# A change to a kernel

A Trainium2 kernel in Tile. Each change is traced through the code before it is run; then its result is given, and at the end why.

## The inputs

From the reference program:

~~~python
kernel_name = 'mk_adaln_d1_jaxref_r4_04c994'
~~~

The reference program's inputs, by name, type and shape:

~~~text
L0_attn_hidden_states: float32 [4, 512, 512]
L0_attn_Wq: float32 [512, 384]
L0_attn_Wk: float32 [512, 384]
L0_attn_Wv: float32 [512, 768]
L0_attn_Wa: float32 [512, 6]
L0_attn_Wb: float32 [512, 6]
L0_attn_Wg: float32 [512, 768]
L0_attn_Wo: float32 [768, 512]
L0_attn_conv_wq: float32 [384, 4]
L0_attn_conv_wk: float32 [384, 4]
L0_attn_conv_wv: float32 [768, 4]
L0_attn_A_log: float32 [6]
L0_attn_dt_bias: float32 [6]
L0_attn_norm_weight: float32 [128]
L0_ffn_w_gate: float32 [2048, 512]
L0_ffn_w_up: float32 [2048, 512]
L0_ffn_w_down: float32 [512, 2048]
L0_c: float32 [4, 512]
L0_wmod: float32 [512, 3072]
~~~

## The kernel

This version passes the check below.

~~~python
from contextlib import ExitStack
import concourse.bass as bass
import concourse.tile as tile
from concourse import mybir
from concourse.masks import make_identity
from concourse._compat import with_exitstack
F32 = mybir.dt.float32
AF = mybir.ActivationFunctionType
ALU = mybir.AluOpType
AX = mybir.AxisListType
PSUM = bass.MemoryType.PSUM
DRAM = bass.MemoryType.DRAM
P = 128
B, T, D = 4, 512, 512
H, DK, DV = 6, 64, 128
FF = 2048
NT = T // P
C = 64
NC = T // C
S = 32
KD = D // P
NP = H // 2
NF = FF // P
NQ = 4
TAPS = 4
EPS = 1e-5
G_FLOOR = -1000.0
FAR = -30000.0
NEVER = -3.0e38
LATER = 4000
@with_exitstack
def adaln_block(
    ctx: ExitStack,
    tc: tile.TileContext,
    x: bass.AP,
    w_q: bass.AP,
    w_k: bass.AP,
    w_v: bass.AP,
    w_ab: bass.AP,
    w_g: bass.AP,
    w_o: bass.AP,
    conv_q: bass.AP,
    conv_k: bass.AP,
    conv_v: bass.AP,
    a_log: bass.AP,
    dt_bias: bass.AP,
    norm_weight: bass.AP,
    w_gate_t: bass.AP,
    w_up_t: bass.AP,
    w_down_t: bass.AP,
    c_t: bass.AP,
    w_mod: bass.AP,
    out: bass.AP,
):
    nc = tc.nc
    vec, act, pool, pe, sp = nc.vector, nc.scalar, nc.gpsimd, nc.tensor, nc.sync
    const = ctx.enter_context(tc.tile_pool(name="const", bufs=1))
    stat = ctx.enter_context(tc.tile_pool(name="stat", bufs=1))
    w1 = ctx.enter_context(tc.tile_pool(name="w1", bufs=1))
    stage_b = ExitStack()
    w2 = stage_b.enter_context(tc.tile_pool(name="w2", bufs=2, side="right"))
    dr = ctx.enter_context(tc.tile_pool(name="dr", bufs=1, space=DRAM))
    ps = ctx.enter_context(tc.tile_pool(name="ps", bufs=2, space=PSUM))
    stage_a = ExitStack()
    pa_ = stage_a.enter_context(tc.tile_pool(name="pa", bufs=2))
    def bank(tag, n, name):
        return ps.tile([P, 512], F32, tag=tag, bufs=n, name=name)
    def fill(name):
        return bank("fill", 3, name)
    scratch = ps.tile([P, 2, 2, 256], F32, tag="prep", bufs=1, name="scratch")
    turn = [0]
    def prep(n):
        turn[0] ^= 1
        return scratch[:, :, turn[0], :n]
    def seq(name):
        return bank("seq", 3, name)
    kd, qd, vd, sd, gd, xmid = ([] for _ in range(6))
    for b in range(B):
        kd.append(dr.tile([P, NP, T], F32, name=f"kd{b}"))
        qd.append(dr.tile([P, NP, T], F32, name=f"qd{b}"))
        vd.append(dr.tile([NT, P, H, DV], F32, name=f"vd{b}"))
        sd.append(dr.tile([NT, DV, H, P], F32, name=f"sd{b}"))
        gd.append(dr.tile([2, 2, H, NT, C + 1], F32, name=f"gd{b}"))
        xmid.append(dr.tile([T, D], F32, name=f"xmid{b}"))
    wsum = [dr.tile([NF // 2, P, 7, 2, P], F32, name=f"wsum{i}") for i in range(2)]
    gate_d = dr.tile([2, B, D], F32, name="gate_d")
    sc_t = const.tile([P, KD, S], F32, name="sc_t")
    pool.memset(sc_t, 0.0)
    c_in = const.tile([P, KD, B], F32, name="c_in")
    sp.dma_start(c_in, c_t.rearrange("(k p) b -> p k b", p=P))
    ident = const.tile([P, P], F32, name="ident")
    make_identity(nc, ident)
    fold = const.tile([P, S], F32, name="fold")
    pool.tensor_add(fold, ident[:, :S], ident[:, S : 2 * S])
    for k in range(2, P // S):
        pool.tensor_add(fold, fold, ident[:, k * S : (k + 1) * S])
    eps = const.tile([P, 1], F32, name="eps")
    pool.memset(eps, EPS)
    mod_t = const.tile([P, 4, KD, B], F32, name="mod_t")
    MOD = {0: 0, 1: 1, 3: 2, 4: 3}
    sel = const.tile([P, 2], F32, name="sel")
    pool.memset(sel, 0.0)
    pool.memset(sel[0:DK, 0:1], 1.0)
    pool.memset(sel[DK:P, 1:2], 1.0)
    upto = const.tile([P, P], F32, name="upto")
    pool.memset(upto, 0.0)
    pool.memset(upto[0:C, 0:C], 1.0)
    pool.memset(upto[C:P, C:P], 1.0)
    pool.affine_select(
        out=upto, in_=upto, pattern=[[1, P]], compare_op=ALU.is_ge, fill=0.0, base=0,
        channel_multiplier=-1,
    )
    far = const.tile([H, NT, 1], F32, name="far")
    pool.memset(far, FAR)
    start = const.tile([P, 2, NT, C + 1], F32, name="start")
    pool.memset(start, NEVER)
    for par in range(2):
        v = start[par * C : (par + 1) * C].rearrange("p u c i -> p (u c) i")[:, :, 1:]
        pool.memset(v, 0.0)
        pool.affine_select(
            out=v, in_=v, pattern=[[0, 2 * NT], [1, C]], compare_op=ALU.is_equal, fill=NEVER,
            base=0, channel_multiplier=-1,
        )
    sc, y8, nk, eq = [], [], [], []
    for b in range(B):
        sc.append(const.tile([P, H, NT], F32, name=f"sc{b}"))
        y8.append(const.tile([P, H, NC], F32, name=f"y8_{b}"))
        nk.append(const.tile([P, H, NT], F32, name=f"nk{b}"))
        eq.append(const.tile([P, H, NT], F32, name=f"eq{b}"))
        pool.memset(y8[b], 0.0)
    warm = const.tile([P, 1], F32, name="warm")
    act.activation(warm, eps, AF.Silu)
    act.activation(sc_t[:, :, :B], c_in, AF.Silu)
    last, steps = [], []
    def between(i):
        if i % 2 and steps:
            steps.pop(0)()
    def after(t):
        pool.tensor_copy(t, last[0][:1, :1])
    def modulation_load(j):
        early = j < 2
        wm = pa_.tile([P, KD, D], F32, tag="ht" if early else "wm", bufs=3 if early else 1, name=f"wm{j}")
        if not early:
            after(wm[:1, 0, :1])
        (act if early else sp).dma_start(
            wm, w_mod[:, j * D : (j + 1) * D].rearrange("(k p) f -> p k f", p=P)
        )
        return j, wm
    def modulation(j, wm):
        pm = fill(f"pm{j}")
        for k in range(KD):
            pe.matmul(pm[k * S : (k + 1) * S, :], sc_t[:, k, :], wm[:, k, :], start=True, stop=True)
        part = pa_.tile([P, D], F32, tag="acc", bufs=4, name=f"part{j}")
        vec.tensor_copy(part, pm)
        if j in MOD:
            pt = fill(f"pmt{j}")[:, : KD * B].rearrange("p (t b) -> p t b", b=B)
            for t in range(KD):
                pe.matmul(pt[:, t, :], part[:, t * P : (t + 1) * P], fold[:, :B], start=True, stop=True)
            vec.tensor_scalar_add(mod_t[:, MOD[j]], pt, 1.0 if j in (1, 4) else 0.0)
            return
        pg = fill(f"pmg{j}")[:B, :]
        pe.matmul(pg, fold[:, :B], part, start=True, stop=True)
        val = pa_.tile([P, D], F32, tag="acc", bufs=4, name=f"val{j}")[:B]
        vec.tensor_copy(val, pg)
        mag = pa_.tile([P, D], F32, tag="acc", bufs=4, name=f"mag{j}")[:B]
        vec.scalar_tensor_tensor(mag, val, -1.0, val, ALU.mult, ALU.max)
        vec.tensor_scalar(val, val, 0.0, 2.0, ALU.is_ge, ALU.mult)
        vec.tensor_scalar_add(val, val, -1.0)
        vec.scalar_tensor_tensor(mag, mag, 0.25, val, ALU.max, ALU.mult)
        pool.dma_start(gate_d[j // 3], mag)
    def weight(src, col, nm):
        t = pa_.tile([P, KD, P], F32, tag="w", bufs=4, name=f"w{nm}")
        sp.dma_start(t, src[:, col * P : (col + 1) * P].rearrange("(k p) f -> p k f", p=P))
        return t
    def load_x(b):
        ts = []
        if b == 2:
            room = w1.tile([P, NT, D], F32, tag="hf", bufs=2, name=f"xt{b}")
        for c in range(NT):
            if b == 2:
                t = room[:, c, :]
            else:
                t = pa_.tile([P, D], F32, tag="xt", bufs=4, name=f"xt{b}_{c}")
            (act if b else sp).dma_start(t, x[b, c * P : (c + 1) * P, :])
            ts.append(t)
        return ts
    for j in (1, 0):
        modulation(*modulation_load(j))
    first_w = weight(w_k, 0, "k0_0")
    xts = load_x(0)
    wab = const.tile([P, KD, S], F32, name="wab")
    pool.memset(wab, 0.0)
    sp.dma_start(wab[:, :, : 2 * H], w_ab.rearrange("(k p) f -> p k f", p=P))
    cw = {}
    for nm, src, n in (("k", conv_k, NP), ("q", conv_q, NP), ("v", conv_v, H)):
        cw[nm] = const.tile([P, n, TAPS], F32, name=f"conv_{nm}")
        sp.dma_start(cw[nm], src.rearrange("(n p) i -> p n i", p=P))
    neg_a = const.tile([P, H], F32, name="neg_a")
    sp.dma_start(neg_a, a_log.partition_broadcast(P))
    act.activation(neg_a, neg_a, AF.Exp)
    pool.tensor_scalar(neg_a, neg_a, -1.0, None, ALU.mult)
    dtb = const.tile([P, H], F32, name="dtb")
    sp.dma_start(dtb, dt_bias.partition_broadcast(P))
    nw = const.tile([P, 1], F32, name="nw")
    sp.dma_start(nw, norm_weight.rearrange("(p o) -> p o", o=1))
    for t in gd:
        for a in range(2):
            sp.dma_start(t[a, 0, :, :, 0:1], far)
    kc, qc, lm1, t11, t22, xs = ([] for _ in range(6))
    for i in range(2):
        kc.append(stat.tile([P, NP, 3, C], F32, name=f"kc{i}"))
        qc.append(stat.tile([P, NP, 3, C], F32, name=f"qc{i}"))
        for t in (kc[i], qc[i]):
            for lo in (0, C):
                pool.tensor_copy(
                    t[lo : lo + C, :, 1, :],
                    ident[lo : lo + C, None, lo : lo + C].broadcast_to([C, NP, C]),
                )
        lm1.append(stat.tile([P, H, 2, C], F32, name=f"lm1_{i}"))
        t11.append(stat.tile([P, H, S], F32, name=f"t11_{i}"))
        t22.append(stat.tile([P, H, S], F32, name=f"t22_{i}"))
        for t in (lm1[i], t11[i], t22[i]):
            pool.memset(t, 0.0)
        t = stat.tile([P, H, C], F32, name=f"xs{i}")
        pool.memset(t, 0.0)
        for par in range(2):
            rows = slice(par * C + S, par * C + C)
            pool.tensor_copy(t[rows, :, S:], ident[rows, None, rows].broadcast_to([S, H, S]))
        xs.append(t)
    def statistics(pool_, xt, mv):
        st = pool_.tile([P, vec.BN_STATS_DIM], F32, tag="st", bufs=2, name="st")
        vec.bn_stats(st, xt)
        vec.bn_aggr(mv, st)
    def normed_t(b, xts):
        ht = pa_.tile([P, KD, T], F32, tag="ht", bufs=3, name=f"ht{b}")
        mv = pa_.tile([P, NT, vec.BN_AGGR_DIM], F32, tag="mv", name=f"mv{b}")
        rstd = pa_.tile([P, NT], F32, tag="rstd", name=f"rstd{b}")
        for c in range(NT):
            statistics(pa_, xts[c], mv[:, c, :])
        act.activation(rstd, mv[:, :, 1], AF.Sqrt, bias=eps)
        vec.reciprocal(rstd, rstd)
        for c in range(NT):
            vec.tensor_scalar(
                xts[c], xts[c], mv[:, c, 0:1], rstd[:, c : c + 1], ALU.subtract, ALU.mult
            )
        for k in range(KD):
            pt = fill(f"pxt{b}_{k}")
            for c in range(NT):
                pe.transpose(pt[:, c * P : (c + 1) * P], xts[c][:, k * P : (k + 1) * P], ident)
            act.activation(
                ht[:, k, :], pt, AF.Identity,
                bias=mod_t[:, 0, k, b : b + 1], scale=mod_t[:, 1, k, b : b + 1],
            )
        return ht
    def decays(bs, hts):
        m = len(bs)
        n = f"{bs[0]}"
        pab = (seq if bs == [0] else fill)(f"pab{n}")
        if m == 1:
            rows = P
            for k in range(KD):
                pe.matmul(
                    pab[k * S : (k + 1) * S, :], wab[:, k, :], hts[bs[0]][:, k, :],
                    start=True, stop=True,
                )
        else:
            rows = m * S
            for k in range(KD):
                for i, b in enumerate(bs):
                    pe.matmul(
                        pab[i * S : (i + 1) * S, :], wab[:, k, :], hts[b][:, k, :],
                        start=(k == 0), stop=(k == KD - 1),
                    )
        ab = pa_.tile([P, T], F32, tag="acc", bufs=4, name=f"ab{n}")[:rows]
        act.copy(ab, pab[:rows])
        pat = (seq if bs == [0] else fill)(f"pat{n}")
        for c in range(NT):
            pe.matmul(
                pat[:, c * P : c * P + m * S], ab[:, c * P : (c + 1) * P],
                fold if m == 1 else ident[:rows, :rows], start=True, stop=True,
            )
        pv = pat.rearrange("p (c b h) -> p b c h", b=P // S, h=S)[:, :m]
        def small(nm):
            return pa_.tile([P, 3, H, NT], F32, tag=nm, bufs=1, name=f"{nm}{n}")[:, :m]
        z, e, t, t2, beta = (small(i) for i in ("z", "e", "t", "t2", "beta"))
        s = e
        gy = pa_.tile([P, 3, 2, H, NT], F32, tag="gy", bufs=1, name=f"gy{n}")[:, :m]
        for i in range(m):
            vec.tensor_tensor(
                z[:, i], pv[:, i, :, 0:H].rearrange("p c h -> p h c"),
                dtb[:, :, None].broadcast_to([P, H, NT]), ALU.add,
            )
        act.activation(beta, pv[:, :, :, H : 2 * H].rearrange("p b c h -> p b h c"), AF.Exp, scale=-1.0)
        flat = [v.rearrange("p b h c -> p (b h c)") for v in (z, e, t, t2, s, beta)]
        fz, fe, ft, ft2, fs, fb = flat
        vec.tensor_scalar_add(fb, fb, 1.0)
        vec.reciprocal(fb, fb)
        vec.scalar_tensor_tensor(fe, fz, -1.0, fz, ALU.mult, ALU.max)
        act.activation(fe, fe, AF.Exp, scale=-1.0)
        vec.tensor_scalar_add(ft, fe, 2.0)
        vec.reciprocal(ft, ft)
        vec.tensor_mul(ft, ft, fe)
        vec.tensor_mul(ft2, ft, ft)
        vec.tensor_scalar_mul(fs, ft2, 1.0 / 17.0)
        for q in (15.0, 13.0, 11.0, 9.0, 7.0, 5.0, 3.0):
            vec.scalar_tensor_tensor(fs, fs, 1.0 / q, ft2, ALU.add, ALU.mult)
        vec.scalar_tensor_tensor(fs, fs, 1.0, ft, ALU.add, ALU.mult)
        vec.tensor_scalar_max(fz, fz, 0.0)
        vec.scalar_tensor_tensor(fs, fs, 2.0, fz, ALU.mult, ALU.add)
        g, y = gy[:, :, 0], gy[:, :, 1]
        for i in range(m):
            vec.tensor_tensor(
                g[:, i], s[:, i], neg_a[:, :, None].broadcast_to([P, H, NT]), ALU.mult
            )
            vec.tensor_scalar_max(g[:, i], g[:, i], G_FLOOR)
        return beta, lambda: stored(bs, m, n, gy, g, y)
    def stored(bs, m, n, gy, g, y):
        pd = (seq if bs == [0] else fill)(f"pd{n}")
        hc = H * NT
        for i in range(m):
            pe.matmul(
                pd[:, i * hc : (i + 1) * hc], upto, g[:, i].rearrange("p h c -> p (h c)"),
                start=True, stop=True,
            )
        act.activation(
            y.rearrange("p b h c -> p b (h c)"), pd[:, : m * hc].rearrange("p (b c) -> p b c", b=m),
            AF.Exp,
        )
        for i, b in enumerate(bs):
            for par in range(2):
                r = slice(par * C, (par + 1) * C)
                pool.tensor_copy(y8[b][r, :, par::2], y[r, i])
            pgt = (seq if bs == [0] else fill)(f"pgt{b}")
            pe.transpose(pgt[: 2 * hc, :P], gy[:, i].rearrange("p a h c -> p (a h c)"), ident)
            gyt = pa_.tile([P, T], F32, tag="acc", bufs=4, name=f"gyt{b}")[: 2 * hc, :P]
            act.copy(gyt, pgt[: 2 * hc, :P])
            act.dma_start(
                gd[b].rearrange("a g h c i -> (g h c) a i")[:, :, 1:],
                gyt.rearrange("p (a i) -> p a i", a=2),
            )
    tails, pending = [], []
    def lagging(tail=None, lag=2):
        if tail is not None:
            tails.append(tail)
        while len(tails) > (lag if tail is not None else 0):
            tails.pop(0)()
    def projected(w, ht, nm):
        pp = fill(f"pp_{nm}")
        for k in range(KD):
            pe.matmul(pp, w[:, k, :], ht[:, k, :], start=(k == 0), stop=(k == KD - 1))
        return pp
    def conv_silu(w, taps, col, ht, nm):
        pp = projected(w, ht, nm)
        acc = pa_.tile([P, T], F32, tag="acc", bufs=4, name=f"acc_{nm}")
        last[:] = [acc]
        act.activation(acc, pp, AF.Copy, scale=taps[:, col, TAPS - 1 : TAPS])
        for i in range(1, TAPS):
            vec.scalar_tensor_tensor(
                acc[:, i:], pp[:, : T - i], taps[:, col, TAPS - 1 - i : TAPS - i], acc[:, i:],
                ALU.mult, ALU.add,
            )
        act.activation(acc, acc, AF.Silu)
        return acc
    def squares(t, dst, p, scale, nm):
        sq = pa_.tile([P, T], F32, tag="sq", bufs=1, name=f"sq_{nm}")
        act.activation(sq, t, AF.Square)
        pn = fill(f"pn_{nm}")
        pv = pn[:, : NT * 2].rearrange("p (c u) -> p c u", u=2)
        for c in range(NT):
            for par in range(2):
                ts = slice(c * P + par * C, c * P + (par + 1) * C)
                pe.matmul(pv[par * C : (par + 1) * C, c, :], sq[:, ts], sel, start=True, stop=True)
        vec.tensor_scalar(
            dst[:, 2 * p : 2 * p + 2, :], pv.rearrange("p c u -> p u c"), scale, None, ALU.mult
        )
    def keys(bs, hts):
        if bs == [0]:
            betas, store = decays(bs, hts)
        sk = {}
        for i, b in enumerate(bs):
            sk[b] = pa_.tile([P, H, NT], F32, tag=f"sk{i}", bufs=1, name=f"sk{b}")
        for p in range(NP):
            w = first_w if bs == [0] and p == 0 else weight(w_k, p, f"k{bs[0]}_{p}")
            for b in bs:
                n = f"k{b}_{p}"
                kt = conv_silu(w, cw["k"], p, hts[b], n)
                act.dma_start(kd[b][:, p, :], kt)
                lagging(lambda a=(kt, sk[b], p, 1.0, n): squares(*a))
            if p == 1 and bs != [0]:
                betas, store = decays(bs, hts)
            if p == (1 if bs == [0] else 2):
                store()
        def scalars():
            for i, b in enumerate(bs):
                act.activation(nk[b], sk[b], AF.Sqrt)
                pool.tensor_scalar(nk[b], nk[b], -1.0, None, ALU.mult)
                vec.reciprocal(sc[b], sk[b])
                vec.scalar_tensor_tensor(sc[b], sc[b], -1.0, betas[:, i], ALU.mult, ALU.mult)
        lagging(scalars)
    def queries(bs, hts):
        for p in range(NP):
            w = weight(w_q, p, f"q{bs[0]}_{p}")
            for b in bs:
                n = f"q{b}_{p}"
                qt = conv_silu(w, cw["q"], p, hts[b], n)
                act.dma_start(qd[b][:, p, :], qt)
                lagging(lambda a=(qt, eq[b], p, float(DK) * EPS, n): squares(*a))
    def values(bs, hts):
        for h in range(H):
            w = weight(w_v, h, f"v{bs[0]}_{h}")
            for b in bs:
                vt = conv_silu(w, cw["v"], h, hts[b], f"v{b}_{h}")
                lagging(lambda a=(b, h, vt): by_token(*a))
                between(h)
    def by_token(b, h, vt):
        pvt = fill(f"pvt{b}_{h}")
        for c in range(NT):
            pe.transpose(pvt[:, c * P : (c + 1) * P], vt[:, c * P : (c + 1) * P], ident)
        v = pa_.tile([P, NT, DV], F32, tag="v", bufs=2, name=f"v{b}_{h}")
        vec.tensor_tensor(
            v, pvt.rearrange("p (c v) -> p c v", c=NT),
            nk[b][:, h, :, None].broadcast_to([P, NT, DV]), ALU.mult,
        )
        sp.dma_start(vd[b][:, :, h, :].rearrange("c p v -> p c v"), v)
    def gates(bs, hts):
        for h in range(H):
            w = weight(w_g, h, f"g{bs[0]}_{h}")
            for b in bs:
                pg = projected(w, hts[b], f"g{b}_{h}")
                sg = pa_.tile([P, T], F32, tag="acc", bufs=4, name=f"sg{b}_{h}")
                act.activation(sg, pg, AF.Silu)
                act.dma_start(
                    sd[b][:, :, h, :].rearrange("c v i -> v c i"), sg.rearrange("p (c i) -> p c i", c=NT)
                )
                if tails:
                    tails.pop(0)()
                between(h)
    ex, at, td, ttd, hf = {}, {}, {}, {}, {}
    def triangles(b):
        n = H * NT * 4
        ad = dr.tile([n, S, S], F32, tag="ad", bufs=2, name=f"ad{b}")
        ec = w2.tile([P, H, NT, C + 1], F32, tag="ec", bufs=1, name=f"ec{b}")
        for par in range(2):
            sp.dma_start(
                ec[par * C : (par + 1) * C].rearrange("p h c i -> p (h c i)"),
                gd[b][par, 0].rearrange("h c i -> (h c i)").partition_broadcast(C),
            )
        kp = w1.tile([P, NP, T], F32, tag="kp", bufs=1, name=f"kp{b}")
        sp.dma_start(kp, kd[b])
        for p in range(NP):
            hs = slice(2 * p, 2 * p + 2)
            ef = ec[:, hs].rearrange("p u c i -> p (u c i)")
            vec.tensor_tensor_scan(
                ef, ef, start.rearrange("p u c i -> p (u c i)"), FAR, ALU.add, ALU.max
            )
            act.activation(ef, ef, AF.Exp)
        for p in range(NP):
            hs = slice(2 * p, 2 * p + 2)
            pool.tensor_tensor(
                ec[:, hs, :, 1:], ec[:, hs, :, 1:],
                sc[b][:, hs, :, None].broadcast_to([P, 2, NT, C]), ALU.mult,
            )
        e = w2.tile([P, 2, H, NT, C], F32, tag="ex", bufs=1, name=f"ex{b}")
        ex[b] = e
        for par in range(2):
            tok = slice(par * C, (par + 1) * C)
            sp.dma_start(
                e[(1 - par) * C : (2 - par) * C, par].rearrange("p h c i -> p (h c) i"),
                gd[b][par, 1].rearrange("h c i -> (h c) i")[:, 1:].partition_broadcast(C),
            )
            sp.dma_start(
                e[tok, par].rearrange("p h c i -> p (h c) i"),
                ec[tok, :, :, 1:].rearrange("p h c i -> p (h c) i"),
            )
        a = w2.tile([P, H, NT, C], F32, tag="at", bufs=1, name=f"at{b}")
        at[b] = a
        for p in range(NP):
            hs = slice(2 * p, 2 * p + 2)
            pv = prep(NT * C).rearrange("p u (c i) -> p u c i", i=C)
            for c in range(NT):
                for par in range(2):
                    ts = slice(c * P + par * C, c * P + (par + 1) * C)
                    for u in range(2):
                        us = slice(u * C, (u + 1) * C)
                        pe.matmul(
                            pv[par * C : (par + 1) * C, u, c, :], kp[us, p, ts], kp[us, p, ts],
                            start=True, stop=True,
                        )
            vec.tensor_tensor(a[:, hs], pv, ec[:, hs, :, 1:], ALU.mult)
        for r in range(4):
            rows = slice(r * S, (r + 1) * S)
            sp.dma_start(
                ad.rearrange("(g r) j i -> r j g i", r=4)[r],
                a[rows, :, :, (r % 2) * S : (r % 2 + 1) * S].rearrange("p h c i -> p (h c) i"),
            )
        pm = w1.tile([n, S, S], F32, tag="pm", name=f"pm_{b}")
        sp.dma_start(pm, ad)
        t = w1.tile([n, S, S], F32, tag="ti", name=f"ti_{b}")
        tmp = w1.tile([n, S * S // 4], F32, tag="tip", name=f"tip_{b}")
        vec.tensor_copy(t, pm.rearrange("p j i -> p i j"))
        vec.memset(t.rearrange("p i j -> p (i j)")[:, :: S + 1], 1.0)
        with tc.high_priority(-LATER if b else 0):
            for j in range(1, S - 1):
                m = S - 1 - j
                v = tmp[:, : m * j].rearrange("p (i c) -> p i c", c=j)
                vec.tensor_tensor(
                    v, pm[:, j, j + 1 :, None].broadcast_to([n, m, j]),
                    t[:, j : j + 1, :j].broadcast_to([n, m, j]), ALU.mult,
                )
                vec.tensor_add(t[:, j + 1 :, :j], t[:, j + 1 :, :j], v)
        vec.tensor_copy(pm, t.rearrange("p i c -> p c i"))
        td[b] = dr.tile([n, S, S], F32, tag="td", bufs=2, name=f"td{b}")
        ttd[b] = dr.tile([n, S, S], F32, tag="ttd", bufs=2, name=f"ttd{b}")
        sp.dma_start(td[b], t)
        sp.dma_start(ttd[b], pm)
    def operands(b, c):
        n = f"{b}_{c}"
        i = (b * NT + c) % 2
        r = w2.tile([P, 2, H, DV], F32, tag="r", bufs=2, name=f"r{n}")
        for par in range(2):
            rows = slice(par * C, (par + 1) * C)
            sp.dma_start(r[rows, par], vd[b][c, rows])
        if c == 0:
            pool.memset(r[C:P, 0], 0.0)
        for par in range(2):
            ts = slice(c * P + par * C, c * P + (par + 1) * C)
            sp.dma_start(kc[i][:, :, 2 * par, :], kd[b][:, :, ts])
            sp.dma_start(qc[i][:, :, 2 * par, :], qd[b][:, :, ts])
        l = w2.tile([P, H, 4, C], F32, tag="l", bufs=2, name=f"l{n}")
        yk = w2.tile([P, H, 2, C], F32, tag="yk", bufs=1, name=f"yk{n}")
        for p in range(NP):
            pv = prep(4 * C).rearrange("p u (s i) -> p u s i", i=C)
            for par in range(2):
                for u in range(2):
                    us = slice(u * C, (u + 1) * C)
                    pe.matmul(
                        pv[:, u, 2 * par : 2 * par + 2, :], kc[i][us, p, par : par + 2, :],
                        qc[i][us, p, par : par + 2, :], start=True, stop=True,
                    )
            hs = slice(2 * p, 2 * p + 2)
            e = ex[b][:, :, hs, c, :].rearrange("p a h i -> p h a i")
            vec.tensor_tensor(l[:, hs, 1:3, :], pv[:, :, 0:4:3, :], e, ALU.mult)
            vec.tensor_tensor(
                l[:, hs, 0:4:3, :], pv[:, :, 1:3, :],
                e[:, :, :, C - 1 : C].broadcast_to([P, 2, 2, C]), ALU.mult,
            )
            vec.tensor_tensor(
                yk[:, hs], pv[:, :, 1:3, :],
                y8[b][:, hs, 2 * c : 2 * c + 2, None].broadcast_to([P, 2, 2, C]), ALU.mult,
            )
        it = lm1[i]
        tb, ttb = (t[b].rearrange("(h c r) i j -> c r i h j", c=NT, r=4)[c] for t in (td, ttd))
        for par in range(2):
            r0 = par * C
            sp.dma_start(t11[i][r0 : r0 + S], tb[2 * par])
            sp.dma_start(t22[i][r0 + S : r0 + C], ttb[2 * par + 1])
            sp.dma_start(it[r0 : r0 + S, :, par, :S], ttb[2 * par])
        halves = [slice(0, C), slice(C, P)]
        px = prep(H * S).rearrange("p a (h i) -> p a h i", i=S)
        for h in range(H):
            for par, hv in enumerate(halves):
                pe.matmul(
                    px[hv, par, h], at[b][hv, h, c], t11[i][hv, h], start=True, stop=True
                )
        for par, hv in enumerate(halves):
            act.copy(xs[i][hv, :, :S], px[hv, par])
        pxt = prep(H * S).rearrange("p a (h i) -> p a h i", i=S)
        for h in range(H):
            for par, hv in enumerate(halves):
                pe.matmul(pxt[hv, par, h], xs[i][hv, h], t22[i][hv, h], start=True, stop=True)
        for par, hv in enumerate(halves):
            act.copy(it[hv, :, par, S:], pxt[hv, par])
        for hs in (slice(0, 3), slice(3, 6)):
            pw = prep(3 * C).rearrange("p a (h i) -> p a h i", i=C)
            for h in range(3):
                for par, hv in enumerate(halves):
                    pe.matmul(
                        pw[halves[1 - par], par, h], yk[hv, hs.start + h, par],
                        it[hv, hs.start + h, par], start=True, stop=True,
                    )
            vec.tensor_copy(it[C:P, hs, 0, :], pw[C:P, 0])
            act.copy(it[0:C, hs, 1, :], pw[0:C, 1])
        return dict(r=r, l=l, it=it)
    def scan(b, c, st, after):
        n = f"{b}_{c}"
        r, l, it = st["r"], st["l"], st["it"]
        o = w2.tile([P, H, DV], F32, tag="o", bufs=2, name=f"o{n}")
        for par in range(2):
            tok = slice(par * C, (par + 1) * C)
            cha = slice((1 - par) * C, (2 - par) * C)
            groups = [slice(0, 3), slice(3, 6)]
            pf = seq(f"pf{n}_{par}")[:, : 3 * DV].rearrange("p (h v) -> p h v", h=3)
            for h in range(3):
                for g in range(2):
                    pe.matmul(
                        pf[g * C : (g + 1) * C, h], it[:, 3 * g + h, par], r[:, par, 3 * g + h],
                        start=True, stop=True,
                    )
            for g, hs in enumerate(groups):
                act.copy(r[tok, par, hs], pf[g * C : (g + 1) * C])
            for hs in groups:
                pm = seq(f"pm{n}_{par}_{hs.start}")[:, : 3 * DV].rearrange("p (h v) -> p h v", h=3)
                for h in range(3):
                    pe.matmul(
                        pm[:, h], l[:, hs.start + h, 2 * par : 2 * par + 2, :],
                        r[:, par, hs.start + h], start=True, stop=True,
                    )
                nxt = r[tok, 1, hs] if par == 0 else after["r"][tok, 0, hs] if after else None
                if nxt is not None:
                    vec.tensor_copy(nxt, pm[tok])
                act.copy(o[tok, hs], pm[cha])
            if pending:
                pending.pop(0)()
        return o
    def finish(b, c, o, ga):
        n = f"{b}_{c}"
        sg = w2.tile([P, H, P], F32, tag="sg", bufs=2, name=f"sg{n}")
        sp.dma_start(sg, sd[b][c])
        xr = w2.tile([P, D], F32, tag="xr", bufs=1, name=f"xr{n}")
        sp.dma_start(xr, x[b, c * P : (c + 1) * P, :])
        osq = w2.tile([P, H, DV], F32, tag="ot", bufs=1, name=f"osq{n}")
        pool.tensor_mul(osq, o, o)
        ms = w2.tile([P, H], F32, tag="ms", name=f"ms{n}")
        vec.tensor_reduce(ms, osq, AX.X, ALU.add)
        vec.scalar_tensor_tensor(ms, ms, 1.0 / DV, eq[b][:, :, c], ALU.mult, ALU.add)
        act.activation(ms, ms, AF.Sqrt)
        vec.reciprocal(ms, ms)
        pool.tensor_tensor(o, o, ms[:, :, None].broadcast_to([P, H, DV]), ALU.mult)
        pending.append(lambda: project(b, c, o, ga, sg, xr))
    def project(b, c, o, ga, sg, xr):
        n = f"{b}_{c}"
        ot = w2.tile([P, H, P], F32, tag="ot", bufs=1, name=f"ot{n}")
        for hs in (slice(0, 3), slice(3, 6)):
            pot = seq(f"pot{n}_{hs.start}")[:, : 3 * P].rearrange("p (h i) -> p h i", h=3)
            for h in range(3):
                pe.transpose(pot[:, h], o[:, hs.start + h, :], ident)
            vec.scalar_tensor_tensor(ot[:, hs], pot, nw, sg[:, hs], ALU.mult, ALU.mult)
        pw = seq(f"pwo{n}")
        for h in range(H):
            pe.matmul(pw, ot[:, h, :], wo[:, h, :], start=(h == 0), stop=(h == H - 1))
        tmp = w1.tile([P, D], F32, tag="tmpa", name=f"tmpa{n}")
        vec.tensor_mul(tmp, pw, ga)
        pool.tensor_add(xr, xr, tmp)
        sp.dma_start(xmid[b][c * P : (c + 1) * P, :], xr)
        mv = w2.tile([P, vec.BN_AGGR_DIM], F32, tag="mv", name=f"mvf{n}")
        rstd = w2.tile([P, 1], F32, tag="rstd", name=f"rstdf{n}")
        statistics(w2, xr, mv)
        act.activation(rstd, mv[:, 1:2], AF.Sqrt, bias=eps)
        vec.reciprocal(rstd, rstd)
        xn = w1.tile([P, D], F32, tag="tmpa", name=f"xn{n}")
        vec.tensor_scalar(xn, xr, mv[:, 0:1], rstd, ALU.subtract, ALU.mult)
        pending.append(lambda: turned(b, c, xn))
    def turned(b, c, xn):
        pt = seq(f"pxn{b}_{c}")
        for k in range(KD):
            pe.transpose(pt[:, k * P : (k + 1) * P], xn[:, k * P : (k + 1) * P], ident)
        for k in range(KD):
            act.activation(
                hf[b][:, k, c * P : (c + 1) * P], pt[:, k * P : (k + 1) * P], AF.Identity,
                bias=mod_t[:, 2, k, b : b + 1], scale=mod_t[:, 3, k, b : b + 1],
            )
    def delta_rule(b):
        ga = w1.tile([P, D], F32, tag="ga", name=f"ga{b}")
        sp.dma_start(ga, gate_d[0, b].partition_broadcast(P))
        hf[b] = w1.tile([P, KD, T], F32, tag="hf", bufs=2, name=f"hf{b}")
        st = operands(b, 0)
        for c in range(NT):
            nxt = operands(b, c + 1) if c + 1 < NT else None
            o = scan(b, c, st, nxt)
            finish(b, c, o, ga)
            st = nxt
    def complete():
        while pending:
            pending.pop(0)()
    TH = T // 2
    def weight_sums():
        for i in range(NF // 2):
            for src, dst, nm in ((w_gate_t, wsum[0], "g"), (w_up_t, wsum[1], "u")):
                w = pa_.tile([P, 7, 2, P], F32, tag="wm", bufs=1, name=f"ws{nm}{i}")
                for a, rows in enumerate((w[:, 0:2], w[:, 4:7:2])):
                    cols = slice((2 * i + a) * P, (2 * i + a + 1) * P)
                    for h in range(2):
                        sp.dma_start(
                            rows[:, h],
                            src[h * TH : (h + 1) * TH, cols].rearrange("(k p) f -> p k f", p=P),
                        )
                a11, a12, s2, s1, a21, s4, a22 = (w[:, j] for j in range(7))
                pool.tensor_add(s1, a21, a22)
                pool.tensor_sub(s2, s1, a11)
                pool.tensor_sub(a21, a11, a21)
                pool.tensor_sub(s4, a12, s2)
                pool.dma_start(dst[i], w)
    def feed_forward(b):
        nonlocal pd_
        gb = pc_.tile([P, D], F32, tag="gb", bufs=1, name=f"gb{b}")
        sp.dma_start(gb, gate_d[1, b].partition_broadcast(P))
        xm = []
        for c in range(NT):
            t = pc_.tile([P, D], F32, tag="xm", bufs=NT, name=f"xm{b}_{c}")
            sp.dma_start(t, xmid[b][c * P : (c + 1) * P, :])
            xm.append(t)
        ht = hf[b]
        b11, b12, b21, b22 = (
            ht[:, 2 * i : 2 * i + 2, j * TH : (j + 1) * TH] for i in range(2) for j in range(2)
        )
        more = ahead.pop("hs", None)
        if more is None:
            more = pc_.tile([P, 3, 2, TH], F32, tag="hs", bufs=1, name=f"hs{b}")
        t1, t2, t3, t4 = more[:, 0], more[:, 1], b12, more[:, 2]
        vec.tensor_sub(t1, b12, b11)
        vec.tensor_sub(t2, b22, t1)
        vec.tensor_sub(t3, b22, b12)
        vec.tensor_sub(t4, b21, t2)
        hids, wdn = {}, {}
        tdn, acc, left = {}, {}, {}
        fast = {2: [1, 2, 3], 3: [0, 1, 2]}.get(b, [])
        def down(q):
            for c in range(NT):
                pd = fill(f"pd{b}_{q}_{c}")
                for i in range(NQ):
                    pe.matmul(
                        pd, hids[q, i // 2][:, i % 2, c * P : (c + 1) * P],
                        wdn[q, i // 2][:, i % 2, :], start=(i == 0), stop=(i == NQ - 1),
                    )
                tmp = pc_.tile([P, D], F32, tag="tmpf", bufs=1, name=f"tmpf{b}_{q}_{c}")
                vec.tensor_mul(tmp, pd, gb)
                pool.tensor_add(xm[c], xm[c], tmp)
                if q == NF // NQ - 1:
                    sp.dma_start(out[b, c * P : (c + 1) * P, :], xm[c])
        def left_factors(q, j):
            hid = hids[q, j]
            a11, a12, a21, a22 = (
                hid[:, k, i * TH : (i + 1) * TH] for i in range(2) for k in range(2)
            )
            t = pd_.tile([P, 3, TH], F32, tag="sd", bufs=4, name=f"sd{b}_{q}_{j}")
            s1, s2, s4 = (t[:, k] for k in range(3))
            pool.tensor_add(s1, a21, a22)
            pool.tensor_sub(s2, s1, a11)
            pool.tensor_sub(a21, a11, a21)
            pool.tensor_sub(s4, a12, s2)
            left[q, j] = a11, a12, a22, a21, s1, s2, s4
        def down_by_seven(q):
            sums = {}
            for j in range(2):
                a11, a12, a22, a21, s1, s2, s4 = left[q, j]
                wd = wdn[q, j].rearrange("p j (h d) -> p j h d", h=2)
                d1, d2, d4, d3 = (tdn[q, j][:, k] for k in range(4))
                sums[j] = [
                    (a11, wd[:, 0, 0]), (a12, wd[:, 1, 0]), (s2, d2), (s1, d1), (a21, d3),
                    (s4, wd[:, 1, 1]), (a22, d4),
                ]
            for c in range(2):
                if q == fast[0]:
                    acc[c] = pd_.tile([P, 7, 2 * P], F32, tag=f"acc{c}", bufs=1, name=f"acc{b}_{c}")
                for k in range(7):
                    o = half(f"pds{b}_{q}_{c}_{k}")
                    for j in range(2):
                        l, r = sums[j][k]
                        pe.matmul(o, l[:, c * P : (c + 1) * P], r, start=j == 0, stop=j == 1)
                    if q == fast[0]:
                        act.copy(acc[c][:, k], o)
                    else:
                        vec.tensor_add(acc[c][:, k], o, acc[c][:, k])
        def quarter(q):
            if q not in fast:
                return down(q)
            down_by_seven(q)
            if q == fast[-1]:
                seven_to_output()
        def seven_to_output():
            for c in range(2):
                p1, p2, p6, p5, p7, p3, p4 = (acc[c][:, k] for k in range(7))
                vec.tensor_add(p6, p6, p1)
                vec.tensor_add(p7, p7, p6)
                vec.tensor_add(p1, p1, p2)
                vec.tensor_add(p2, p6, p5)
                vec.tensor_add(p2, p2, p3)
                vec.tensor_add(p4, p4, p7)
                vec.tensor_add(p5, p5, p7)
                for i, lo, hi in ((c, p1, p2), (c + 2, p4, p5)):
                    for k, v in enumerate((lo, hi)):
                        ds = slice(k * TH, (k + 1) * TH)
                        vec.tensor_mul(v, v, gb[:, ds])
                        pool.tensor_add(xm[i][:, ds], xm[i][:, ds], v)
                    if fast[-1] == NQ - 1:
                        sp.dma_start(out[b, i * P : (i + 1) * P, :], xm[i])
        halves = []
        def half(n):
            if not halves:
                t = fill(f"ph{n}")
                halves.extend((t[:, :TH], t[:, TH:]))
            return halves.pop(0)
        def two_blocks(o, n, src, i):
            w = pc_.tile([P, 7, 2, P], F32, tag="fw", bufs=2, name=f"w{n}")
            sp.dma_start(w[:, :4], src[i // 2][:, :4])
            sp.dma_start(w[:, 4:], src[i // 2][:, 4:])
            a11, a12, s2, s1, s3, s4, a22 = (w[:, j] for j in range(7))
            def product(l, r):
                o = half(n)
                for k in range(2):
                    pe.matmul(o, l[:, k], r[:, k], start=k == 0, stop=k == 1)
                return o
            c11, c12, c21, c22 = (o[:, i, j] for i in range(2) for j in range(2))
            p1, u, v, p5 = c11, c12, c21, c22
            act.copy(p1, product(a11, b11))
            pp2 = product(a12, b21)
            vec.tensor_add(u, product(s2, t2), p1)
            vec.tensor_add(c11, pp2, p1)
            act.copy(p5, product(s1, t1))
            vec.tensor_add(v, product(s3, t3), u)
            vec.tensor_add(u, u, p5)
            vec.tensor_add(c22, v, p5)
            vec.tensor_add(c12, product(s4, b22), u)
            vec.tensor_add(c21, product(a22, t4), v)
        for i in range(0, NF, 2):
            q, j = divmod(i, NQ)
            j //= 2
            cs = slice(i * P, (i + 2) * P)
            wd = pc_.tile([P, 2, D], F32, tag="fwd", bufs=2, name=f"wdn{b}_{i}")
            sp.dma_start(wd, w_down_t[cs, :].rearrange("(j p) d -> p j d", p=P))
            wdn[q, j] = wd
            hid = pc_.tile([P, 2, T], F32, tag="hid", bufs=3, name=f"hid{b}_{i}")
            up = ahead.pop("up", None)
            if up is None:
                up = pc_.tile([P, 2, T], F32, tag="up", bufs=2, name=f"up{b}_{i}")
            for o, nm, src in ((hid, "g", wsum[0]), (up, "u", wsum[1])):
                two_blocks(o.rearrange("p a (h t) -> p a h t", h=2), f"{nm}{b}_{i}", src, i)
            act.activation(hid, hid, AF.Silu)
            vec.tensor_mul(hid, hid, up)
            hids[q, j] = hid
            if i == 2:
                complete()
                if b == 2:
                    stage_b.close()
                    pd_ = ctx.enter_context(
                        tc.tile_pool(name="pd", bufs=2, side="right", reuse_waits="tile")
                    )
            if q in fast:
                for k in (j,):
                    t = pd_.tile([P, 4, 2 * P], F32, tag="td", bufs=4, name=f"td{b}_{q}_{k}")
                    wd = wdn[q, k].rearrange("p j (h d) -> p j h d", h=2)
                    d1, d2, d4, d3 = (t[:, m] for m in range(4))
                    pool.tensor_sub(d1, wd[:, 0, 1], wd[:, 0, 0])
                    pool.tensor_sub(d2, wd[:, 1, 1], d1)
                    pool.tensor_sub(d4, wd[:, 1, 0], d2)
                    pool.tensor_sub(d3, wd[:, 1, 1], wd[:, 0, 1])
                    tdn[q, k] = t
                    left_factors(q, k)
            if j == 0 and q > 0:
                quarter(q - 1)
        quarter(NF // NQ - 1)
    pd_ = None
    hts = {0: normed_t(0, xts)}
    keys([0], hts)
    queries([0], hts)
    rest = list(range(1, B))
    xts = {b: load_x(b) for b in rest[:2]}
    loaded = []
    def step(j):
        if loaded:
            modulation(*loaded.pop())
        if j < 6:
            loaded.append(modulation_load(j))
    steps.extend(lambda j=j: step(j) for j in range(2, 7))
    values([0], hts)
    triangles(0)
    for b in rest[:2]:
        hts[b] = normed_t(b, xts[b])
    gates([0], hts)
    for b in rest[2:]:
        hts[b] = normed_t(b, load_x(b))
    wo = const.tile([P, H, D], F32, name="wo")
    after(wo[:1, 0, :1])
    sp.dma_start(wo, w_o.rearrange("(h p) f -> p h f", p=P))
    delta_rule(0)
    keys(rest, hts)
    queries(rest, hts)
    complete()
    weight_sums()
    values([1], hts)
    gates([1], hts)
    triangles(1)
    values(rest[1:], hts)
    delta_rule(1)
    gates([2], hts)
    complete()
    gates([3], hts)
    stage_a.close()
    pc_ = ctx.enter_context(tc.tile_pool(name="pc", bufs=2, reuse_waits="tile"))
    ahead = dict(
        hs=pc_.tile([P, 3, 2, TH], F32, tag="hs", bufs=1, name="hs0"),
        up=pc_.tile([P, 2, T], F32, tag="up", bufs=2, name="up0_0"),
    )
    triangles(2)
    feed_forward(0)
    delta_rule(2)
    triangles(3)
    feed_forward(1)
    delta_rule(3)
    feed_forward(2)
    feed_forward(3)
_PRE = "L0_attn_"
def kernel(**inputs):
    import numpy as np
    import concourse.bacc as bacc
    from concourse.bass_utils import run_bass_kernel_spmd
    a = {k: np.asarray(v) for k, v in inputs.items()}
    laid_out = [
        ("x", a[_PRE + "hidden_states"]),
        ("w_q", a[_PRE + "Wq"]),
        ("w_k", a[_PRE + "Wk"]),
        ("w_v", a[_PRE + "Wv"]),
        ("w_ab", np.concatenate([a[_PRE + "Wa"], a[_PRE + "Wb"]], axis=1)),
        ("w_g", a[_PRE + "Wg"]),
        ("w_o", a[_PRE + "Wo"]),
        ("conv_q", a[_PRE + "conv_wq"]),
        ("conv_k", a[_PRE + "conv_wk"]),
        ("conv_v", a[_PRE + "conv_wv"]),
        ("a_log", a[_PRE + "A_log"]),
        ("dt_bias", a[_PRE + "dt_bias"]),
        ("norm_weight", a[_PRE + "norm_weight"]),
        ("w_gate_t", a["L0_ffn_w_gate"].T),
        ("w_up_t", a["L0_ffn_w_up"].T),
        ("w_down_t", a["L0_ffn_w_down"].T),
        ("c_t", a["L0_c"].T),
        ("w_mod", a["L0_wmod"]),
    ]
    nc = bacc.Bacc("TRN2", target_bir_lowering=False, num_devices=1)
    arrays, args = {}, []
    for name, v in laid_out:
        v = np.ascontiguousarray(v)
        arrays[f"in_{name}_dram"] = v
        args.append(
            nc.dram_tensor(f"in_{name}_dram", v.shape, mybir.dt.from_np(v.dtype), kind="ExternalInput").ap()
        )
    out = nc.dram_tensor("out_dram", (B, T, D), F32, kind="ExternalOutput").ap()
    with tile.TileContext(nc) as tc:
        adaln_block(tc, *args, out)
    r = run_bass_kernel_spmd(nc, [arrays], core_ids=[0])
    return r.results[0]["out_dram"]
~~~

## The check

Each version is built for the chip and then run in the instruction-level simulator with its race detector on. The run must end, and the outputs must be finite and agree with the reference within bounds. A version can fail by a data race, a semaphore race, a deadlock, NaN or inf, wrong values, a read of memory that it has not written, or a refusal by the build. The simulator fills memory that was never written with NaN and refuses most reads of bytes that still belong to an earlier tile. Tile gives a tile its slot at its first write; tiles of one tag take their slots in the order in which the code first writes them, while other ready work may be reordered; a deadlock over slots is found when the kernel is built.

## Change 1, to the kernel above

~~~diff
--- before.py
+++ after.py
@@ -692,11 +692,12 @@
                 pool.dma_start(dst[i], w)
     def feed_forward(b):
         nonlocal pd_
-        gb = pc_.tile([P, D], F32, tag="gb", bufs=1, name=f"gb{b}")
+        own = pd_ if b == B - 1 else pc_
+        gb = own.tile([P, D], F32, tag="gb", bufs=1, name=f"gb{b}")
         sp.dma_start(gb, gate_d[1, b].partition_broadcast(P))
         xm = []
         for c in range(NT):
-            t = pc_.tile([P, D], F32, tag="xm", bufs=NT, name=f"xm{b}_{c}")
+            t = own.tile([P, D], F32, tag="xm", bufs=NT, name=f"xm{b}_{c}")
             sp.dma_start(t, xmid[b][c * P : (c + 1) * P, :])
             xm.append(t)
         ht = hf[b]
@@ -816,7 +817,7 @@
             q, j = divmod(i, NQ)
             j //= 2
             cs = slice(i * P, (i + 2) * P)
-            wd = pc_.tile([P, 2, D], F32, tag="fwd", bufs=2, name=f"wdn{b}_{i}")
+            wd = own.tile([P, 2, D], F32, tag="fwd", bufs=2, name=f"wdn{b}_{i}")
             sp.dma_start(wd, w_down_t[cs, :].rearrange("(j p) d -> p j d", p=P))
             wdn[q, j] = wd
             hid = pc_.tile([P, 2, T], F32, tag="hid", bufs=3, name=f"hid{b}_{i}")
@@ -828,7 +829,7 @@
             act.activation(hid, hid, AF.Silu)
             vec.tensor_mul(hid, hid, up)
             hids[q, j] = hid
-            if i == 2:
+            if i == (0 if b == B - 1 else 2):
                 complete()
                 if b == 2:
                     stage_b.close()
@@ -836,19 +837,21 @@
                         tc.tile_pool(name="pd", bufs=2, side="right", reuse_waits="tile")
                     )
             if q in fast:
-                for k in (j,):
-                    t = pd_.tile([P, 4, 2 * P], F32, tag="td", bufs=4, name=f"td{b}_{q}_{k}")
-                    wd = wdn[q, k].rearrange("p j (h d) -> p j h d", h=2)
-                    d1, d2, d4, d3 = (t[:, m] for m in range(4))
-                    pool.tensor_sub(d1, wd[:, 0, 1], wd[:, 0, 0])
-                    pool.tensor_sub(d2, wd[:, 1, 1], d1)
-                    pool.tensor_sub(d4, wd[:, 1, 0], d2)
-                    pool.tensor_sub(d3, wd[:, 1, 1], wd[:, 0, 1])
-                    tdn[q, k] = t
-                    left_factors(q, k)
+                t = pd_.tile([P, 4, 2 * P], F32, tag="td", bufs=4, name=f"td{b}_{q}_{j}")
+                wd = wdn[q, j].rearrange("p j (h d) -> p j h d", h=2)
+                d1, d2, d4, d3 = (t[:, m] for m in range(4))
+                pool.tensor_sub(d1, wd[:, 0, 1], wd[:, 0, 0])
+                pool.tensor_sub(d2, wd[:, 1, 1], d1)
+                pool.tensor_sub(d4, wd[:, 1, 0], d2)
+                pool.tensor_sub(d3, wd[:, 1, 1], wd[:, 0, 1])
+                tdn[q, j] = t
+                left_factors(q, j)
             if j == 0 and q > 0:
                 quarter(q - 1)
-        quarter(NF // NQ - 1)
+        if b == 2:
+            pending.append(lambda: quarter(NQ - 1))
+        else:
+            quarter(NQ - 1)
     pd_ = None
     hts = {0: normed_t(0, xts)}
     keys([0], hts)
~~~

### Trace

1. The diff, hunk by hunk.
 - H1: `own = pd_ if b == B - 1 else pc_`. `gb` (bufs 1) and `xm` (bufs 4) come from `own`.
 - H2: `wd`, tag `fwd`, bufs 2, comes from `own`.
 - H3: `complete()` runs at i == 0 for b == 3, and at i == 2 otherwise.
 - H4: `for k in (j,)` is flattened; `k` becomes `j` in the `td` tile, `tdn` and `left_factors`.
 - H5: for b == 2, `quarter(3)` is appended to `pending`; the other batches call it directly.

2. Is `pd_` a pool when `own` reads it? The calls run `feed_forward(2)`, then `feed_forward(3)`. Inside batch 2, at i == 2, `pd_ = ctx.enter_context(tc.tile_pool(name="pd", ...))` runs. The condition `i == (0 if b == B - 1 else 2)` is still i == 2 for b = 2. `nonlocal pd_` makes the value visible, so at b = 3 `own` is that pool. For b = 0, 1 and 2 `own` is `pc_`, already open. There is no None call.

3. Space. `pd` held td 4 x 4096 = 16384, sd 4 x 3072 = 12288 and acc0 + acc1 = 2 x 7168 = 14336, in all 43008 bytes per partition. It gains gb 2048, xm 4 x 2048 = 8192 and fwd 2 x 4096 = 8192, giving 61440. The pool sits on side "right", where `w2` was closed just before. `w2` held r 12288, ec 6240, ex 12288, at 6144, l 12288, yk 3072, o 6144, sg 6144, xr 2048 and ot 3072, which is 69728 plus the small tiles. 61440 lies more than 8 KiB below that. `pc_` keeps its tags (about 60 KiB) and already coexisted with `w2` from its opening to `stage_b.close()`. The enlarged pool therefore fits where `w2` had fitted.

4. Who runs the deferred quarter? `pending` is popped in `scan` and in `complete`. After `feed_forward(2)` no `scan` follows. `complete()` inside batch 3 at i == 0 pops it. The list is otherwise empty: everything from `delta_rule(3)` was popped by batch 2's `complete()` at i == 2, before the append. The quarter thus runs exactly once, and `sp.dma_start(out[b, i * P ...], xm[i])` with `fast[-1] == NQ - 1` (3 == 3) writes all four row blocks of batch 2: c = 0 gives i = 0, 2 and c = 1 gives i = 1, 3.

5. Which names does the lambda see? It captures the `quarter` of the batch 2 call, whose `b`, `fast`, `gb`, `xm`, `acc`, `hids`, `wdn`, `tdn` and `left` are locals of that call. `NQ - 1` is a constant. `down_by_seven(q)` takes its own `q`, so the loop variable does not leak in.

6. Does a `hid` slot get reused under the deferred quarter? It reads `left[3, 0]` and `left[3, 1]`, which hold views of hid2_12 and hid2_14. With bufs = 3 the first writes run ... 2_10, 2_12, 2_14, 3_0. hid3_0 needs 2_10's slot. 2_10 is q = 2, j = 1, last read by `quarter(2)`, called at batch 2 i = 12 (q = 3, j = 0), which precedes it. The three live tiles are then 2_12, 2_14 and 3_0. hid3_2 wants 2_12's slot, and its readers are in `complete()` at i = 0, ahead of i = 2. With the old i == 2 placement, hid3_2 would have been written ahead of those readers in code and `hids` would depend on a later release; H3 removes that situation.

7. Weights: the deferred products read `wdn[3, j]`, in `pc_` fwd slots of 2_12 and 2_14. Batch 3's `wd` comes from `pd_`, so no batch 3 load touches them. Within batch 3, wdn3_4 is traced at i = 4 before `quarter(0)` reads wdn3_0, with bufs = 2. Can that lock? The load of 3_4 waits for the release of 3_0. The readers in `quarter(0)` need hid3_0, hid3_2, td and sd of q = 0, and PSUM halves. `two_blocks` at i = 4 does not use `wd`, so its `fill` tiles retire. Ahead of `quarter(0)` only td3_1_0's subtractions wait on 3_4, and `quarter(0)` uses none of that tile. As other ready work may pass the blocked load, the chain ends.

8. td and sd, four slots each: batch 2 writes q = 1, 2, 3, two apiece. At the deferral, 2_3_0 and 2_3_1 are live. `quarter(2)` has read q = 2's pair, so two slots can come free. td3_0_0 is first written after `complete()` at i = 0 and td3_0_1 at i = 2; both use the free pair. td3_1_0 at i = 4 needs 2_3_0, whose readers ran at i = 0. The slots suffice.

9. acc0 and acc1, bufs 1: batch 2's are allocated at `quarter(1)`, with `q == fast[0]`, and read last by `seven_to_output` in the deferred call. Batch 3's are first written in `quarter(0)` at i = 4. That order is right, and the new tile waits for the old one's release.

10. gb and xm of batch 2 stay in `pc_` and are used until the deferred output. Had batch 3 taken the `pc_` slots, its loads would wait on readers later in the trace. Its tiles are in `pd_`, with separate slots, and are written by `sp.dma_start(gb, ...)` and the four xm loads before any read. The source `xmid[3]` is a DRAM tile stored by `project`, all traced by batch 2's i == 2, so the read dependency is tracked.

11. PSUM halves: could a half be left over in batch 2's `halves`? Each i uses 7 + 7 = 14 and each fast quarter 2 x 7 = 14, both even. The list is empty when the deferral starts, and batch 3's separate list is empty after its 14 at i = 0. Each product opens and closes its group before the other half's begins. The Trainium skill's PSUM page says `first_mm` clears bits but not data over the bank, so the finished half keeps its values.

12. The `hs` tile (bufs 1) for batch 3 is written at entry. Batch 2's t1, t2 and t4 are last read in `two_blocks`, ending at i = 14, and the deferred quarter does not read them. `b12` of hf[3] is updated in place after `turned(3, ...)` has run in batch 2's `complete()`. The `fw` and `up` tiles are likewise not held by the quarter.

13. H4 changes names only: `for m in range(4)` stays inside its generator, and `tdn[q, j]` has the same keys that `down_by_seven` reads. `j` is unchanged before `if j == 0 and q > 0`.

14. Weighing: no fault was found. The riskiest new access is the deferred read of hid2_12 and hid2_14 beside hid3_0; `if i == (0 if b == B - 1 else 2)` closes it, since it places the reads ahead of hid3_2. The remaining doubt is placement inside the enlarged right-hand pool, which step 3 bounds. The forecast is that the kernel builds, ends and agrees with the reference.

Verdict before the run: it passes the check (chance of passing: 92 in 100).

### Result

The version passed the check.

## Why change 1 passed

A near version deadlocked:

~~~text
DeadlockException: Deadlock detected!
Tile wdn3_0_7658 (needed by I-7659, InstDMACopy from kernel.py::821) is waiting for a slot of tag 'fwd' of pool 'pc' (bufs=2); all of that tag's slots are held by wdn2_12_7444, wdn2_14_7568.
Tile hid3_2_7735 (needed by I-7743, InstTensorCopy from kernel.py::806) is waiting for a slot of tag 'hid' of pool 'pc' (bufs=3); all of that tag's slots are held by hid2_12_7446, hid2_14_7570, hid3_0_7660.
Tile phg3_2_7763 (needed by I-7764, InstMatmult from kernel.py::802) is waiting for a slot of tag 'fill' of pool 'ps' (bufs=3); all of that tag's slots are held by phg3_2_7740, phg3_2_7746, phg3_2_7754.
[cut]
~~~

From that version to this one:

~~~diff
--- before.py
+++ after.py
@@ -818,5 +818,5 @@
             j //= 2
             cs = slice(i * P, (i + 2) * P)
-            wd = pc_.tile([P, 2, D], F32, tag="fwd", bufs=2, name=f"wdn{b}_{i}")
+            wd = own.tile([P, 2, D], F32, tag="fwd", bufs=2, name=f"wdn{b}_{i}")
             sp.dma_start(wd, w_down_t[cs, :].rearrange("(j p) d -> p j d", p=P))
             wdn[q, j] = wd
@@ -830,5 +830,5 @@
             vec.tensor_mul(hid, hid, up)
             hids[q, j] = hid
-            if i == 2:
+            if i == (0 if b == B - 1 else 2):
                 complete()
                 if b == 2:
~~~

The risk is slot order. `pending.append(lambda: quarter(NQ - 1))` defers batch 2's last quarter, which still reads hid2_12, hid2_14, wdn2_12 and wdn2_14. `hid` has three slots, so hid3_0 fits and hid3_2 needs a slot the quarter holds. `if i == (0 if b == B - 1 else 2)` places `complete()` ahead of hid3_2's first write.

The near version tested `i == 2`, after `two_blocks`. Its message shows hid3_2 waiting on hid2_12, hid2_14 and hid3_0, while all three `fill` slots hold phg3_2 products. Their drain starts with the copy into hid3_2. The quarter that would free hid2_12 needs `fill` banks written later in tag order, so a cycle closes (the quarter's own link is likely, as the message is cut).

The message also lists wdn3_0 waiting on wdn2_12 and wdn2_14. `wd = own.tile(` gives batch 3 separate slots in `pd_`, removing that wait. Whether either edit alone suffices is not run. The deciding rule, first writes of a tag in code order, comes from the check's text; the message shows which tiles still hold the slots.

Deferral happens once: `pending` is empty at the append, and batch 3's `complete()` pops it.

On a chip. No chip run of this version is shown, and a pass in the simulator leaves that open.

The trace in hindsight. The forecast was right. Step 6 decided it: hid3_0 takes hid2_10's slot and the deferred readers precede hid3_2. Step 7 adds the `fwd` separation. Recounted: `pd` 43008 growing to 61440 bytes, listed `w2` tiles 69728, `pc_` 61440, halves 14 per trip and 14 per fast quarter. 

Step 6 left the old placement's outcome vague; the near run shows it is a build deadlock, through the `fill` banks that step did not follow. The pass settles step 3's doubt about the right-hand placement, which rested on a bound rather than the allocator's own lines, and step 7's argument that the blocked wdn3_4 load closes no chain.

To carry over. When a block that reads rotating tiles is deferred into the next batch, count each tag's slots and place the deferred call before the first write that needs a slot it holds, following the shared PSUM tag as well. Where that call still holds all the slots of a tag, give tiles of that tag loaded before the call separate slots, which removes their wait.
